# A change to a kernel

A Trainium2 kernel in Tile for eight cores. Each change is traced through the code before it is run; then its result is given, and at the end why.

## The inputs

From the reference program:

~~~python
kernel_name = 'mk_macaron_d1_jaxref_r8_867f2d'
_drawn_inputs = setup_float32
def setup_float32(seed: int=0):
    np.random.seed(seed)
    _w = jnp.asarray
    def _L0_attn_setup():
        import jax, jax.numpy as jnp
        import numpy as np
        B, L, D = (2, 256, 128)
        H, HD = (16, 64)
        LD = 32
        key = jax.random.key(0)
        ks = jax.random.split(key, 6)
        s = lambda fan_in: 1.0 / np.sqrt(fan_in)
        x_bld = jax.random.normal(ks[0], (B, L, D), dtype=jnp.float32)
        Wq = jax.random.normal(ks[1], (D, H, HD), dtype=jnp.float32) * s(D)
        Wkv_down = jax.random.normal(ks[2], (D, LD), dtype=jnp.float32) * s(D)
        Wk_up = jax.random.normal(ks[3], (LD, H, HD), dtype=jnp.float32) * s(LD)
        Wv_up = jax.random.normal(ks[4], (LD, H, HD), dtype=jnp.float32) * s(LD)
        Wout = jax.random.normal(ks[5], (H, HD, D), dtype=jnp.float32) * s(H * HD)
        return {'x_bld': x_bld, 'Wq': Wq, 'Wkv_down': Wkv_down, 'Wk_up': Wk_up, 'Wv_up': Wv_up, 'Wout': Wout}
    _L0_attn_in = _L0_attn_setup()
    def _L0_ffn_setup():
        import jax, jax.numpy as jnp
        import numpy as np
        INT4_QMAX = 7.0
        def simulate_quantize_int4(w):
            scale = jnp.max(jnp.abs(w)) / INT4_QMAX
            q = jnp.clip(jnp.round(w / scale), -8.0, 7.0)
            return q * scale
        key = jax.random.key(0)
        k_x, k_w, k_bias, k_a, k_b = jax.random.split(key, 5)
        d_in, features, rank = (128, 128, 16)
        x = jax.random.normal(k_x, (4, 1024, d_in), dtype=jnp.float32)
        kernel = jax.random.normal(k_w, (d_in, features), dtype=jnp.float32)
        bias = jax.random.normal(k_bias, (features,), dtype=jnp.float32)
        a = jax.random.normal(k_a, (d_in, rank), dtype=jnp.float32) * (1.0 / np.sqrt(d_in))
        b = jax.random.normal(k_b, (rank, features), dtype=jnp.float32) * 0.01
        return {'x': x, 'kernel': kernel, 'bias': bias, 'a': a, 'b': b}
    _L0_ffn_in = _L0_ffn_setup()
    _d = {'L0_attn_x_bld': _L0_attn_in['x_bld'], 'L0_attn_Wq': _L0_attn_in['Wq'], 'L0_attn_Wkv_down': _L0_attn_in['Wkv_down'], 'L0_attn_Wk_up': _L0_attn_in['Wk_up'], 'L0_attn_Wv_up': _L0_attn_in['Wv_up'], 'L0_attn_Wout': _L0_attn_in['Wout'], 'L0_ffn_kernel': _L0_ffn_in['kernel'], 'L0_ffn_bias': _L0_ffn_in['bias'], 'L0_ffn_a': _L0_ffn_in['a'], 'L0_ffn_b': _L0_ffn_in['b']}
    _x0 = _d['L0_attn_x_bld']
    _d['L0_attn_x_bld'] = jax.random.normal(jax.random.fold_in(jax.random.key(0), 1), (16, 512, 128), dtype=_x0.dtype)
    del _x0
    return _d
def setup_float32(seed=0):
    import zlib
    import numpy as np
    out = dict(_drawn_inputs(seed))
    spreads = {}
    factors = {'L0_ffn_a': 8.0, 'L0_ffn_b': 8.0}
    for name, (base, spread) in spreads.items():
        noise = np.random.default_rng([zlib.crc32(name.encode()), seed]).standard_normal(out[name].shape)
        drawn = base * np.exp(spread * noise) if base else spread * noise
        out[name] = jnp.asarray(drawn.astype(out[name].dtype))
    for name, factor in factors.items():
        out[name] = (out[name] * factor).astype(out[name].dtype)
    return out
def setup_inputs():
    return {k: jnp.asarray(v).astype(jnp.bfloat16) for k, v in setup_float32(0).items()}
~~~

## The kernel

This version passes the check below.

~~~python
import concourse.bass as bass
from concourse import mybir
from concourse.libnrt import PhysicalAddress, get_dma_mask_from_physical, logical_to_physical_core_id
BF = mybir.dt.bfloat16
F32 = mybir.dt.float32
ALU = mybir.AluOpType
ACTF = mybir.ActivationFunctionType
AX = mybir.AxisListType
NT = 8
MAGIC = 12582912.0
R7 = 0.14285714924335479736328125
def input_shard_spec():
    return {"L0_attn_x_bld": (("core_a", "core_b", "hbm"), None, None)}
def kernel(tc, ins, outs):
    nc = tc.nc
    out = outs[0]
    x = ins["L0_attn_x_bld"]
    Wq, Wkv = ins["L0_attn_Wq"], ins["L0_attn_Wkv_down"]
    Wk, Wv, Wo = ins["L0_attn_Wk_up"], ins["L0_attn_Wv_up"], ins["L0_attn_Wout"]
    kern, bias, la, lb = ins["L0_ffn_kernel"], ins["L0_ffn_bias"], ins["L0_ffn_a"], ins["L0_ffn_b"]
    V, S, G, PE = nc.vector, nc.scalar, nc.gpsimd, nc.tensor
    with tc.sbuf_pool(name="cst", bufs=1) as cst, \
         tc.sbuf_pool(name="wk", bufs=5) as wk, \
         tc.sbuf_pool(name="pp", bufs=6) as pp, \
         tc.sbuf_pool(name="fb", bufs=2) as fb, \
         tc.psum_pool(name="ps", bufs=2) as ps, \
         tc.psum_pool(name="py", bufs=2) as py, \
         tc.psum_pool(name="pm", bufs=2) as pm:
        def m_tile(shape, dt, name):
            return pm.tile(shape, dt, name=name, tag="m")
        x_sb = cst.tile([128, NT, 128], BF, name="x_sb")
        xv = x.rearrange("b (t p) d -> p (b t) d", p=128)
        kern_sb = cst.tile([128, 128], BF, name="kern_sb")
        wq_sb = cst.tile([128, 8, 128], BF, name="wq_sb")
        wk_sb = cst.tile([32, 8, 128], BF, name="wk_sb")
        a_sb = cst.tile([128, 16], BF, name="a_sb")
        b_sb = cst.tile([16, 128], BF, name="b_sb")
        wkv_sb = cst.tile([128, 32], BF, name="wkv_sb")
        bias_bc = cst.tile([128, 128], BF, name="bias_bc")
        wv_sb = cst.tile([32, 8, 128], BF, name="wv_sb")
        wo_sb = cst.tile([128, 8, 128], BF, name="wo_sb")
        nc.sync.dma_start(out=kern_sb[:], in_=kern[:, :])
        S.dma_start(out=x_sb[:, 0:4, :], in_=xv[:, 0:4, :])
        nc.sync.dma_start(out=a_sb[:], in_=la[:, :])
        S.dma_start(out=wk_sb[:], in_=Wk.rearrange("c (p two) k -> c p (two k)", two=2))
        S.preload_act_table_set("natural_log_exp_and_others")
        nc.sync.dma_start(out=b_sb[:], in_=lb[:, :])
        nc.sync.dma_start(out=wq_sb[:], in_=Wq.rearrange("d (p two) k -> d p (two k)", two=2))
        nc.sync.dma_start(out=wkv_sb[:], in_=Wkv[:, :])
        nc.sync.dma_start(out=bias_bc[:], in_=bias.rearrange("(o f) -> o f", o=1).to_broadcast((128, 128)))
        nc.sync.dma_start(out=x_sb[:, 4:8, :], in_=xv[:, 4:8, :])
        nc.sync.dma_start(out=wv_sb[:], in_=Wv.rearrange("c (p two) k -> c p (two k)", two=2))
        nc.sync.dma_start(out=wo_sb[:], in_=Wo.rearrange("(p two) k o -> (two k) p o", two=2))
        ones = cst.tile([128, 128], BF, name="ones")
        ident = cst.tile([128, 128], BF, name="ident")
        cen = cst.tile([128, 128], BF, name="cen")
        wkT = cst.tile([128, 8, 2, 32], BF, name="wkT")
        wkvZ = cst.tile([128, 640], BF, name="wkvZ")
        eps = cst.tile([128, 1], F32, name="eps")
        mhalf = cst.tile([128, 4], F32, name="mhalf")
        v1 = cst.tile([128, NT, 33], BF, name="v1")
        wvT = cst.tile([128, 8, 128], BF, name="wvT")
        recv = cst.tile([128, 8, NT, 128], BF, name="recv")
        warm = cst.tile([128, 512], BF, name="warm")
        recvx = cst.tile([128, 8, NT, 128], BF, name="recvx")
        recvf = cst.tile([1, 8, 1], F32, name="recvf")
        flag = cst.tile([1, 1], F32, name="flag")
        V.memset(warm[:], 0.0)
        V.memset(ones[:], 1.0)
        G.memset(cen[:], -1.0 / 128)
        G.affine_select(out=ident[:], in_=ones[:], pattern=[[-1, 128]], base=0, channel_multiplier=1,
                        compare_op=ALU.is_equal, fill=0.0)
        G.affine_select(out=cen[:], in_=cen[:], pattern=[[-1, 128]], base=0, channel_multiplier=1,
                        compare_op=ALU.not_equal, fill=127.0 / 128)
        V.memset(wkT[:], 0.0)
        V.memset(wkvZ[:], 0.0)
        V.memset(eps[:], 1e-5)
        V.memset(v1[:], 1.0)
        V.memset(mhalf[:], -0.5)
        G.memset(wvT[:], 0.0)
        G.memset(recv[:, :, 7, :], 0.0)
        x1 = cst.tile([128, NT, 128], BF, name="x1")
        xpb = cst.tile([128, NT, 128], F32, name="xpb")
        x1nT = cst.tile([128, NT, 128], BF, name="x1nT")
        xT = cst.tile([128, NT, 128], BF, name="xT")
        latZ = cst.tile([128, NT, 4, 128], BF, name="latZ")
        lat4 = cst.tile([128, NT, 128], BF, name="lat4")
        wkv4 = cst.tile([128, 4, 32], BF, name="wkv4")
        V.memset(latZ[:, 2:4, :, :], 0.0)
        G.memset(latZ[:, 4:8, :, :], 0.0)
        qT = cst.tile([128, 2, 4, 512], BF, name="qT")
        r_all = cst.tile([128, NT, 16], F32, name="r_all")
        weff = cst.tile([128, 128], BF, name="weff")
        wc = cst.tile([128, 128], BF, name="wc")
        hb = cst.tile([128, 128], BF, name="hb")
        wqk = cst.tile([128, 4, 128], BF, name="wqk")
        wvo = cst.tile([128, 4, 128], BF, name="wvo")
        yn_all = cst.tile([128, NT, 4, 4, 32], BF, name="yn_all")
        osb = cst.tile([128, NT, 128], BF, name="osb")
        def small(n):
            return cst.tile([128, 1], F32, name=n)
        def warm_up(n, cols=512):
            for _ in range(n):
                pz = py.tile([128, 512], F32, name="pz", tag="y")
                PE.matmul(pz[:, 0:cols], warm[:, 0:128], warm[:, 0:cols], start=True, stop=True)
        def stats(src, n, mv):
            st = wk.tile([128, 4, 6], F32, name="st")
            for i in range(n):
                V.bn_stats(out=st[:, i, :], in_=src[:, i, :])
            for i in range(n):
                V.bn_aggr(out=mv[:, i, :], in_=st[:, i, :])
        def rstd(mv, n, on_act):
            ve = wk.tile([128, 4], F32, name="ve")
            rs = wk.tile([128, 4], F32, name="rs")
            if on_act:
                S.activation(ve[:, 0:n], mv[:, 0:n, 1], ACTF.Ln, bias=eps[:])
                S.activation(rs[:, 0:n], ve[:, 0:n], ACTF.Exp, scale=-0.5)
            else:
                G.tensor_scalar(out=ve[:, 0:n], in0=mv[:, 0:n, 1], scalar1=1e-5, scalar2=None, op0=ALU.add)
                G.tensor_tensor(out=rs[:, 0:n], in0=ve[:, 0:n], in1=mhalf[:, 0:n], op=ALU.pow)
            return rs
        def new_mv():
            return wk.tile([128, 4, 2], F32, name="mv")
        def norm(src, mv, rs, i, dst):
            V.tensor_scalar(out=dst, in0=src, scalar1=mv[:, i, 0:1], scalar2=rs[:, i:i + 1],
                            op0=ALU.subtract, op1=ALU.mult)
        def ffn_psum(t, w, xt):
            pf = m_tile([128, 128], F32, "pf")
            PE.matmul(pf[:], xt, w[:], start=True, stop=True)
            return pf
        def put_x1(t, pf, rs):
            V.scalar_tensor_tensor(out=x1[:, t, :], in0=pf[:], scalar=rs, in1=xpb[:, t, :], op0=ALU.mult, op1=ALU.add)
        def q_half(t, h):
            pq = m_tile([128, 2, 128], F32, "pq")
            for i in range(2):
                PE.matmul(pq[:, i, :], wqk[:, 2 * h + i, :], x1nT[:, t, :], start=True, stop=True, skip_group_check=True)
            return pq
        def lat_half(t, h, pool=None):
            pl = m_tile([128, 2, 128], F32, "pl") if pool is None else pool.tile([128, 2, 128], F32, name="pl", tag="y")
            for i in range(2):
                j = 2 * h + i
                PE.matmul(pl[:, i, :], wkvZ[:, j * 128:j * 128 + 128], x1nT[:, t, :], start=True, stop=True,
                          skip_group_check=True)
            return pl
        def v_proj(t):
            pvv = m_tile([128, 32], F32, "pvv")
            PE.matmul(pvv[:], x1nT[:, t, :], wkv_sb[:], start=True, stop=True)
            V.tensor_copy(v1[:, t, 0:32], pvv[:])
        def q_cols(t):
            return qT[:, t // 4, :, (t % 4) * 128:(t % 4) * 128 + 128]
        def bias_add(t0, n):
            G.tensor_tensor(out=xpb[:, t0:t0 + n, :], in0=x_sb[:, t0:t0 + n, :],
                            in1=hb[:].unsqueeze(1).to_broadcast((128, n, 128)), op=ALU.add)
        def front1(t0):
            yield 1, 0.55
            ts = slice(t0, t0 + 2)
            c0 = (t0 - 4) * 128
            pf = m_tile([128, 2, 128], F32, "pf2")
            for i in range(2):
                PE.matmul(pf[:, i, :], xT[:, t0 + i, :], wc[:], start=(i == 0), stop=(i == 1), skip_group_check=True)
            for i in range(2):
                put_x1(t0 + i, pf[:, i, :], state["rs4"][:, t0 - 4 + i:t0 - 3 + i])
            if t0 == 6:
                state["x1"] = cc.remote_dma_broadcast_einops(recvx[:], x1[:], remote_sem=cc.sems[5],
                                                             repeat="R p t c -> S p R t c")
            yield 1, 0.6
            mv = new_mv()
            stats(x1[:, ts, :], 2, mv)
            rs = rstd(mv, 2, False)
            yield 3, 0.45
            xn = wk.tile([128, 2, 128], BF, name="xn4")
            for i in range(2):
                norm(x1[:, t0 + i, :], mv, rs, i, xn[:, i, :])
            yield 2, 0.2
            pt2 = m_tile([128, 2, 128], BF, "pt2")
            for i in range(2):
                PE.transpose(pt2[:, i, :], xn[:, i, :], ident[:])
            V.tensor_copy(x1nT[:, ts, :], pt2[:])
            yield 1, 0.33
            xf = x1nT[:, ts, :].rearrange("p t c -> p (t c)")
            pl = m_tile([128, 2, 128], F32, "pl4")
            PE.matmul(pl[:], wkv4[:].rearrange("p r c -> p (r c)"), xf, start=True, stop=True)
            V.tensor_copy(lat4[:, ts, :], pl[:])
            for j in range(4):
                nc.sync.dma_start(out=latZ[32 * j:32 * j + 32, ts, j, :], in_=lat4[32 * j:32 * j + 32, ts, :])
            for g in range(4):
                yield (1 if g % 2 == 0 else 0), 0.33
                pq = m_tile([128, 256], F32, "pq4")
                PE.matmul(pq[:], wqk[:, g, :], xf, start=True, stop=True)
                V.tensor_copy(qT[:, 1, g, c0:c0 + 256], pq[:])
            yield 1, 0.13
            pvv = m_tile([128, 2, 32], F32, "pvv4")
            for i in range(2):
                PE.matmul(pvv[:, i, :], x1nT[:, t0 + i, :], wkv_sb[:], start=(i == 0), stop=(i == 1), skip_group_check=True)
            V.tensor_copy(v1[:, ts, 0:32], pvv[:])
        def tail(ts):
            n, t0, last = len(ts), ts[0], ts[-1] == NT - 1
            ynT = wk.tile([128, 2, 4, 128], BF, name="ynT")
            for k, t in enumerate(ts):
                yield (2 if k == 0 else 1), 0.33
                pt = m_tile([128, 4, 128], BF, "pty")
                for g in range(4):
                    PE.transpose(pt[:, g, :], yn_all[:, t, g, :, :].rearrange("p a c -> p (a c)"), ident[:])
                V.tensor_copy(ynT[:, k, :, :], pt[:])
            yield 1, 0.35 + 0.28 * n
            po = m_tile([128, 2, 128], F32, "pox")
            for k, t in enumerate(ts):
                for g in range(4):
                    PE.matmul(po[:, k, :], ynT[:, k, g, :], wvo[:, g, :], start=(g == 0), stop=(g == 3),
                              skip_group_check=True)
            x2 = wk.tile([128, 2, 128], BF, name="x2")
            V.tensor_tensor(out=x2[:, 0:n, :], in0=po[:, 0:n, :], in1=x1[:, t0:t0 + n, :], op=ALU.add)
            mv = new_mv()
            stats(x2, n, mv)
            rs = rstd(mv, n, last)
            x2b = wk.tile([128, 2, 128], F32, name="x2b")
            hbb = hb[:].unsqueeze(1).to_broadcast((128, n, 128))
            if not last:
                G.tensor_tensor(out=x2b[:, 0:n, :], in0=x2[:, 0:n, :], in1=hbb, op=ALU.add)
            yield 1, 0.2
            pt3 = m_tile([128, 2, 128], BF, "pt3")
            for k in range(n):
                PE.transpose(pt3[:, k, :], x2[:, k, :], ident[:])
            xT3 = wk.tile([128, 2, 128], BF, name="xT3")
            V.tensor_copy(xT3[:, 0:n, :], pt3[:, 0:n, :])
            if last:
                V.tensor_tensor(out=x2b[:, 0:n, :], in0=x2[:, 0:n, :], in1=hbb, op=ALU.add)
            yield 2, 0.27 * n
            pf = m_tile([128, 2, 128], F32, "pf3")
            for k in range(n):
                PE.matmul(pf[:, k, :], xT3[:, k, :], wc[:], start=True, stop=True, skip_group_check=True)
            for k, t in enumerate(ts):
                V.scalar_tensor_tensor(out=osb[:, t, :], in0=pf[:, k, :], scalar=rs[:, k:k + 1], in1=x2b[:, k, :],
                                       op0=ALU.mult, op1=ALU.add)
            if last:
                return
            inc = cc.remote_dma_broadcast_einops(recv[:, :, t0:t0 + n, :], osb[:, t0:t0 + n, :],
                                                 remote_sem=cc.sems[t0 // 2], repeat="R p t c -> S p R t c")
            yield 3, 0.0
            cc.wait_inc(cc.sems[t0 // 2], inc, acquire=[recv[:, :, t0:t0 + n, :]])
            for t in ts:
                nc.sync.dma_start(out=ov[:, :, t, :], in_=recv[:, :, t, :])
        chunks = []
        for t in range(NT):
            for jp in range(2):
                kbs = [t % 4] + list(range(t % 4))
                for i, kb in enumerate(kbs):
                    chunks.append((t // 4, t % 4, jp, kb, i == 0, i == len(kbs) - 1))
        state = {}
        def emit_S(c):
            b, qt, jp, kb, first, last = c
            s = ps.tile([128, 2, 4, 128], F32, name="s")
            for jj in range(2):
                PE.matmul(s[:, jj, :, :], latZ[:, b * 4 + kb, jp * 2 + jj, :],
                          qT[:, b, :, qt * 128:qt * 128 + 128], start=True, stop=True)
            p = pp.tile([128, 2, 4, 128], BF, name="p")
            S.activation(p[:], s[:], ACTF.Exp, scale=0.125)
            if kb == qt:
                G.affine_select(out=p[:], in_=p[:], pattern=[[0, 8], [1, 128]], base=0, channel_multiplier=-1,
                                compare_op=ALU.is_ge, fill=0.0)
            return p
        def emit_AV(c, p):
            b, qt, jp, kb, first, last = c
            t = b * 4 + qt
            if first:
                state["y", t, jp] = py.tile([128, 4, 2, 33], F32, name="y")
            y, yn = state["y", t, jp], yn_all[:, t, :, :, :]
            for g in range(4):
                for jj in range(2):
                    PE.matmul(y[:, g, jj, :], p[:, jj, g, :], v1[:, b * 4 + kb, :],
                              start=first and g == 0 and jj == 0, stop=last and g == 3 and jj == 1,
                              skip_group_check=True)
            if last:
                rr = r_all[:, t, jp * 8:jp * 8 + 8].rearrange("p (g j) -> p g j", g=4)
                V.reciprocal(rr, y[:, :, :, 32])
                V.tensor_tensor(out=yn[:, :, jp * 2:jp * 2 + 2, :], in0=y[:, :, :, 0:32],
                                in1=rr.unsqueeze(3).to_broadcast((128, 4, 2, 32)), op=ALU.mult)
                if jp == 1:
                    if t in (1, 3, 5):
                        tasks.append(Task(tail((t - 1, t)), None))
                    elif t >= 6:
                        tasks.append(Task(tail((t,)), None))
        tasks = []
        clock = [0]
        class Task:
            def __init__(self, gen, tile, after=None):
                self.gen, self.tile, self.after, self.done, self.step = gen, tile, after, False, 0
                gap, self.cost = next(gen)
                self.ready = clock[0] + gap - 1
            def run(self):
                nxt = next(self.gen, None)
                self.step += 1
                if nxt is None:
                    self.done = True
                    tasks.remove(self)
                else:
                    self.ready, self.cost = clock[0] + nxt[0], nxt[1]
        def run_tasks(budget):
            left = 2
            for t in list(tasks):
                while (left and not t.done and t.ready <= clock[0] and (left == 2 or t.cost <= budget + 0.05)
                       and (t.after is None or t.after())):
                    budget -= t.cost
                    left -= 1
                    t.run()
        def need(t):
            for k in list(tasks):
                if k.tile is not None and k.tile <= t:
                    while not k.done:
                        k.run()
        ov = out.rearrange("(r b) (t p) d -> p r (b t) d", r=8, p=128)
        with tc.collective(replica_groups=[list(range(8))], shared_outs=[recv[:], recvx[:], recvf[:]], sems=7) as cc:
          with tc.manual_schedule(engines={mybir.EngineType.PE, mybir.EngineType.Activation, mybir.EngineType.DVE,
                                           mybir.EngineType.SP, mybir.EngineType.Pool}):
            amax = cst.tile([128, 1], BF, name="amax")
            warm_up(4)
            warm_up(1, 256)
            V.tensor_reduce(out=amax[:], in_=kern_sb[:], axis=AX.X, op=ALU.max, apply_absolute_value=True)
            pa = m_tile([1, 128], BF, "pa")
            PE.transpose(pa[:], amax[:], ident[:])
            gmax = cst.tile([1, 1], BF, name="gmax")
            V.tensor_reduce(out=gmax[:], in_=pa[:], axis=AX.X, op=ALU.max)
            warm_up(1)
            pg = m_tile([128, 1], F32, "pg")
            PE.matmul(pg[:], ones[0:1, :], gmax[:], start=True, stop=True)
            pat = m_tile([16, 128], BF, "pat")
            PE.transpose(pat[:], a_sb[:], ident[:])
            aT = cst.tile([16, 128], BF, name="aT")
            S.mul(aT[:], pat[:], 0.5)
            pk = ps.tile([128, 8, 32], BF, name="pk", tag="s")
            for i in range(8):
                PE.transpose(pk[:, i, :], wk_sb[:, i, :], ident[0:32, 0:32])
            S.copy(wkT[0:64, :, 0, :], pk[0:64, :, :])
            S.copy(wkT[64:128, :, 1, :], pk[64:128, :, :])
            ptx = m_tile([128, 3, 128], BF, "ptx3")
            for i in range(1, 4):
                PE.transpose(ptx[:, i - 1, :], x_sb[:, i, :], ident[:])
            warm_up(2, 256)
            rg, gm, s0, e0, e1, scale = small("rg"), small("gm"), small("s0"), small("e0"), small("e1"), small("scale")
            rinv, d0, d1, nd, hs = small("rinv"), small("d0"), small("d1"), small("nd"), small("hs")
            q0 = cst.tile([128, 128], F32, name="q0")
            q1 = cst.tile([128, 128], F32, name="q1")
            V.tensor_copy(gm[:], pg[:])
            V.reciprocal(rg[:], pg[:])
            V.tensor_scalar(out=s0[:], in0=gm[:], scalar1=R7, scalar2=None, op0=ALU.mult)
            V.tensor_scalar(out=rinv[:], in0=rg[:], scalar1=7.0, scalar2=None, op0=ALU.mult)
            V.scalar_tensor_tensor(out=e0[:], in0=s0[:], scalar=-8.0, in1=gm[:], op0=ALU.mult, op1=ALU.add)
            V.tensor_scalar(out=q0[:], in0=kern_sb[:], scalar1=rinv[:], scalar2=384.0, op0=ALU.mult, op1=ALU.add)
            V.tensor_tensor(out=e1[:], in0=e0[:], in1=s0[:], op=ALU.add)
            mv0 = new_mv()
            stats(x_sb[:, 0:1, :], 1, mv0)
            rs0 = rstd(mv0, 1, True)
            S.mul(hb[:], bias_bc[:], 0.5)
            xn0 = cst.tile([128, 128], BF, name="xn0")
            G.tensor_scalar(out=xn0[:], in0=x_sb[:, 0, :], scalar1=mv0[:, 0, 0:1], scalar2=rs0[:, 0:1],
                            op0=ALU.subtract, op1=ALU.mult)
            bias_add(0, 1)
            bias_add(1, 3)
            S.copy(xT[:, 1:4, :], ptx[:])
            wqT = cst.tile([128, 8, 128], BF, name="wqT")
            for half in range(2):
                pt = ps.tile([128, 4, 128], BF, name="ptq", tag="s")
                for i in range(4):
                    PE.transpose(pt[:, i, :], wq_sb[:, half * 4 + i, :], ident[:])
                S.copy(wqT[:, half * 4:half * 4 + 4, :], pt[:])
            V.scalar_tensor_tensor(out=scale[:], in0=e1[:], scalar=R7, in1=s0[:], op0=ALU.mult, op1=ALU.add)
            V.tensor_scalar(out=q0[:], in0=q0[:], scalar1=-384.0, scalar2=None, op0=ALU.add)
            V.scalar_tensor_tensor(out=d0[:], in0=scale[:], scalar=-8.0, in1=gm[:], op0=ALU.mult, op1=ALU.add)
            V.tensor_scalar(out=hs[:], in0=scale[:], scalar1=0.5, scalar2=None, op0=ALU.mult)
            V.tensor_tensor(out=d1[:], in0=d0[:], in1=scale[:], op=ALU.add)
            V.tensor_tensor(out=nd[:], in0=d1[:], in1=rg[:], op=ALU.mult)
            V.scalar_tensor_tensor(out=q1[:], in0=q0[:], scalar=nd[:], in1=q0[:], op0=ALU.mult, op1=ALU.add)
            warm_up(1, 256)
            pt0 = m_tile([128, 128], BF, "pt0")
            PE.transpose(pt0[:], xn0[:], ident[:])
            S.copy(xT[:, 0, :], pt0[:])
            pab = m_tile([128, 128], F32, "pab")
            PE.matmul(pab[:], aT[:], b_sb[:], start=True, stop=True)
            V.tensor_scalar(out=q1[:], in0=q1[:], scalar1=MAGIC, scalar2=-MAGIC, op0=ALU.add, op1=ALU.add)
            V.tensor_scalar(out=q1[:], in0=q1[:], scalar1=-8.0, scalar2=7.0, op0=ALU.max, op1=ALU.min)
            pw = ps.tile([128, 8, 64], F32, name="pw", tag="s")
            for i in range(8):
                PE.matmul(pw[:, i, :], wqT[:, i, :], wkT[:, i, :, :], start=(i == 0), stop=(i == 7), skip_group_check=True)
            S.copy(wqk[:], pw[:].rearrange("p (g i) c -> p g (i c)", g=4))
            V.scalar_tensor_tensor(out=weff[:], in0=q1[:], scalar=hs[:], in1=pab[:], op0=ALU.mult, op1=ALU.add)
            warm_up(2, 128)
            pf0 = ffn_psum(0, weff, xT[:, 0, :])
            pc = m_tile([128, 128], F32, "pc")
            PE.matmul(pc[:], cen[:], weff[:], start=True, stop=True)
            warm_up(3, 256)
            S.copy(wc[:], pc[:])
            mv1 = new_mv()
            st1 = wk.tile([128, 4, 6], F32, name="st")
            V.bn_stats(out=st1[:, 0, :], in_=x_sb[:, 1, :])
            V.bn_stats(out=st1[:, 1, :], in_=x_sb[:, 2, :])
            V.tensor_tensor(out=x1[:, 0, :], in0=pf0[:], in1=xpb[:, 0, :], op=ALU.add)
            V.bn_stats(out=st1[:, 2, :], in_=x_sb[:, 3, :])
            mva = new_mv()
            st2 = wk.tile([128, 4, 6], F32, name="st")
            V.bn_stats(out=st2[:, 0, :], in_=x1[:, 0, :])
            V.bn_aggr(out=mv1[:, 0, :], in_=st1[:, 0, :])
            V.bn_aggr(out=mva[:, 0, :], in_=st2[:, 0, :])
            V.bn_aggr(out=mv1[:, 1, :], in_=st1[:, 1, :])
            V.bn_aggr(out=mv1[:, 2, :], in_=st1[:, 2, :])
            mv4 = cst.tile([128, 4, 2], F32, name="mv4")
            st4 = cst.tile([128, 4, 6], F32, name="st4")
            rsa = rstd(mva, 1, True)
            rs1 = rstd(mv1, 3, True)
            pf = py.tile([128, 3, 128], F32, name="pf123", tag="y")
            for i in range(3):
                PE.matmul(pf[:, i, :], xT[:, 1 + i, :], wc[:], start=(i == 0), stop=(i == 2), skip_group_check=True)
            ptx4 = ps.tile([128, 4, 128], BF, name="ptx4", tag="s")
            for i in range(4):
                PE.transpose(ptx4[:, i, :], x_sb[:, 4 + i, :], ident[:])
            warm_up(3, 256)
            V.tensor_copy(wkvZ[:].rearrange("p (r z) -> p r z", z=160)[:, :, 0:32],
                          wkv_sb[:].unsqueeze(1).to_broadcast((128, 4, 32)))
            V.tensor_copy(wkv4[:], wkv_sb[:].unsqueeze(1).to_broadcast((128, 4, 32)))
            V.bn_stats(out=st4[:, 0, :], in_=x_sb[:, 4, :])
            xn2 = cst.tile([128, 4, 128], BF, name="xn2")
            norm(x1[:, 0, :], mva, rsa, 0, xn2[:, 0, :])
            V.bn_stats(out=st4[:, 1, :], in_=x_sb[:, 5, :])
            put_x1(1, pf[:, 0, :], rs1[:, 0:1])
            mvb = new_mv()
            stats(x1[:, 1:2, :], 1, mvb)
            V.bn_stats(out=st4[:, 2, :], in_=x_sb[:, 6, :])
            pt2 = m_tile([128, 128], BF, "pt2")
            PE.transpose(pt2[:], xn2[:, 0, :], ident[:])
            warm_up(2, 256)
            S.copy(x1nT[:, 0, :], pt2[:])
            S.copy(xT[:, 4:8, :], ptx4[:])
            put_x1(2, pf[:, 1, :], rs1[:, 1:2])
            pqs = [m_tile([128, 2, 128], F32, "pqs") for _ in range(2)]
            for g in range(4):
                PE.matmul(pqs[g // 2][:, g % 2, :], wqk[:, g, :], x1nT[:, 0, :],
                          start=(g % 2 == 0), stop=(g % 2 == 1), skip_group_check=True)
            pls = [ps.tile([128, 2, 128], F32, name="pls", tag="s") for _ in range(2)]
            for j in range(4):
                PE.matmul(pls[j // 2][:, j % 2, :], wkvZ[:, j * 128:j * 128 + 128], x1nT[:, 0, :],
                          start=(j % 2 == 0), stop=(j % 2 == 1), skip_group_check=True)
            warm_up(3, 256)
            S.copy(q_cols(0)[:, 0:2, :], pqs[0][:])
            V.tensor_copy(q_cols(0)[:, 2:4, :], pqs[1][:])
            S.copy(latZ[:, 0, 0:2, :], pls[0][:])
            V.tensor_copy(latZ[:, 0, 2:4, :], pls[1][:])
            rsb = rstd(mvb, 1, True)
            mv2 = new_mv()
            stats(x1[:, 2:3, :], 1, mv2)
            rs2 = rstd(mv2, 1, False)
            norm(x1[:, 1, :], mvb, rsb, 0, xn2[:, 1, :])
            p_0 = emit_S(chunks[0])
            p_1 = emit_S(chunks[1])
            pt2 = py.tile([128, 128], BF, name="pt2b", tag="y")
            PE.transpose(pt2[:], xn2[:, 1, :], ident[:])
            put_x1(3, pf[:, 2, :], rs1[:, 2:3])
            mvc = new_mv()
            stc = wk.tile([128, 4, 6], F32, name="st")
            V.bn_stats(out=stc[:, 0, :], in_=x1[:, 3, :])
            V.tensor_copy(x1nT[:, 1, :], pt2[:])
            V.bn_aggr(out=mvc[:, 0, :], in_=stc[:, 0, :])
            norm(x1[:, 2, :], mv2, rs2, 0, xn2[:, 2, :])
            pqh = [q_half(1, h) for h in range(2)]
            pls = [lat_half(1, h, py) for h in range(2)]
            for h in range(2):
                V.tensor_copy(q_cols(1)[:, 2 * h:2 * h + 2, :], pqh[h][:])
            S.copy(latZ[:, 1, 0:2, :], pls[0][:])
            pt2 = m_tile([128, 128], BF, "pt2")
            PE.transpose(pt2[:], xn2[:, 2, :], ident[:])
            V.tensor_copy(latZ[:, 1, 2:4, :], pls[1][:])
            V.tensor_copy(x1nT[:, 2, :], pt2[:])
            rsc = rstd(mvc, 1, True)
            def make_wvo():
                yield 1, 0.4
                pv = m_tile([128, 8, 32], BF, "pv")
                for i in range(8):
                    PE.transpose(pv[:, i, :], wv_sb[:, i, :], ident[0:32, 0:32])
                for par in range(2):
                    for hh in range(2):
                        V.tensor_copy(wvT[hh * 64:hh * 64 + 64, par::2, par * 64 + hh * 32:par * 64 + hh * 32 + 32],
                                      pv[hh * 64:hh * 64 + 64, par::2, :])
                for h in range(2):
                    yield 1, 0.33
                    po = m_tile([128, 2, 128], F32, "po")
                    for i in range(4):
                        PE.matmul(po[:, i // 2, :], wvT[:, 4 * h + i, :], wo_sb[:, 4 * h + i, :], start=(i == 0),
                                  stop=(i == 3), skip_group_check=True)
                    V.tensor_copy(wvo[:, 2 * h:2 * h + 2, :], po[:])
            def front0(t):
                if t == 3:
                    yield 1, 0.22
                    norm(x1[:, t, :], mvc, rsc, 0, xn2[:, t, :])
                    yield 1, 0.13
                    pt2 = m_tile([128, 128], BF, "pt2")
                    PE.transpose(pt2[:], xn2[:, t, :], ident[:])
                    V.tensor_copy(x1nT[:, t, :], pt2[:])
                else:
                    yield 1, 0.2
                pl = m_tile([128, 128], F32, "pl3")
                PE.matmul(pl[:], wkv4[:].rearrange("p r c -> p (r c)"), x1nT[:, t, :], start=True, stop=True)
                V.tensor_copy(lat4[:, t, :], pl[:])
                for j in range(4):
                    nc.sync.dma_start(out=latZ[32 * j:32 * j + 32, t, j, :], in_=lat4[32 * j:32 * j + 32, t, :])
                for h in range(2):
                    yield 1 - h, 0.33
                    V.tensor_copy(q_cols(t)[:, 2 * h:2 * h + 2, :], q_half(t, h)[:])
                yield 1, 0.1
                v_proj(t)
            clock[0] = 2
            f3 = Task(front0(3), 3, lambda: clock[0] > 3)
            f4 = Task(front1(4), 4, lambda: clock[0] > 5)
            f6 = Task(front1(6), 6, lambda: f4.step > 1)
            fw = Task(make_wvo(), None, lambda: f6.step > 1)
            tasks[:0] = [Task(front0(2), 2), f3, f4, f6, fw]
            pend = [(chunks[0], p_0), (chunks[1], p_1)]
            LAG = 3
            for i, c in enumerate(chunks):
                if i < 2:
                    continue
                clock[0] = i
                need(c[0] * 4 + c[1])
                p = emit_S(c)
                pend.append((c, p))
                budget = 1.0
                if i == 2:
                    v_proj(0)
                    v_proj(1)
                if i == 3:
                    V.bn_stats(out=st4[:, 3, :], in_=x_sb[:, 7, :])
                    for k in range(4):
                        V.bn_aggr(out=mv4[:, k, :], in_=st4[:, k, :])
                    state["rs4"] = rstd(mv4, 4, False)
                if i == 4:
                    bias_add(4, 2)
                if i == 7:
                    bias_add(6, 2)
                if len(pend) > LAG:
                    if pend[0][0][5]:
                        budget -= 0.45
                    emit_AV(*pend.pop(0))
                run_tasks(budget)
            while pend:
                clock[0] += 1
                emit_AV(*pend.pop(0))
                run_tasks(1.0)
            ok = cst.tile([128, NT, 16], F32, name="ok")
            okb = cst.tile([128, 128], BF, name="okb")
            G.tensor_scalar(out=ok[:], in0=r_all[:], scalar1=1e-20, scalar2=1e20, op0=ALU.max, op1=ALU.min)
            def check_rows():
                yield 2, 0.2
                V.tensor_tensor(out=okb[:], in0=ok[:].rearrange("p t h -> p (t h)"),
                                in1=r_all[:].rearrange("p t h -> p (t h)"), op=ALU.is_equal)
                yield 1, 0.2
                pn = m_tile([1, 128], F32, "pn")
                PE.matmul(pn[:], ones[:, 0:1], okb[:], start=True, stop=True)
                low = cst.tile([1, 1], F32, name="low")
                V.tensor_reduce(out=low[:], in_=pn[:], axis=AX.X, op=ALU.min)
                V.tensor_scalar(out=flag[:], in0=low[:], scalar1=127.5, scalar2=None, op0=ALU.is_lt)
                state["f"] = cc.remote_dma_broadcast_einops(recvf[:], flag[:], remote_sem=cc.sems[6],
                                                            repeat="R p c -> S p R c")
            tasks.append(Task(check_rows(), None))
            while tasks:
                clock[0] += 1
                run_tasks(1.0)
            for arm in tc.SwitchCoreId([mybir.EngineType.Pool], n=128):
                  rank = arm.logical % 8
                  root = logical_to_physical_core_id(arm.logical - rank, trn_type="TRN2")
                  me = arm.pa.phys
                  if rank:
                      pa = PhysicalAddress.from_phys(root)
                      cc.remote_dma(recv[:, rank, 7, :], osb[:, 7, :], remote_sem=cc.sems[4], pid=pa.pnc,
                                    routing_id=pa.rid, dma_engine_mask=get_dma_mask_from_physical(me, root))
                  else:
                      total = sum(bin(get_dma_mask_from_physical(
                          logical_to_physical_core_id(arm.logical + r, trn_type="TRN2"), me)).count("1")
                          for r in range(1, 8))
                      cc.wait_inc(cc.sems[4], total, acquire=[recv[:, 1:8, 7, :]])
            cc.wait_inc(cc.sems[5], state["x1"], acquire=[recvx[:]])
            cc.wait_inc(cc.sems[6], state["f"], acquire=[recvf[:]])
            nc.sync.dma_start(out=ov[:, 0, 7, :], in_=osb[:, 7, :])
            nc.sync.dma_start(out=ov[:, 1:8, 7, :], in_=recv[:, 1:8, 7, :])
            anyf = cst.tile([1, 1], mybir.dt.int32, name="anyf")
            V.tensor_reduce(out=anyf[:], in_=recvf[:], axis=AX.XY, op=ALU.max)
        def safe_attention():
            xv1 = recvx[:].rearrange("p r (b t) d -> p (r b) t d", b=2)
            fv = out.rearrange("b (t p) d -> p b t d", p=128)
            with tc.For_i(0, 16, 1) as bi:
                xb = fb.tile([128, 4, 128], BF, name="xb")
                V.tensor_copy(xb[:].unsqueeze(1), xv1[:, bass.ds(bi, 1), :, :])
                mv = new_mv()
                stats(xb, 4, mv)
                rs = rstd(mv, 4, False)
                fo = fb.tile([128, 4, 128], BF, name="fo")
                for t in range(4):
                    xn = fb.tile([128, 128], BF, name="xn")
                    norm(xb[:, t, :], mv, rs, t, xn[:])
                    pt = m_tile([128, 128], BF, "ptn")
                    PE.transpose(pt[:], xn[:], ident[:])
                    V.tensor_copy(x1nT[:, t, :], pt[:])
                    for h in range(2):
                        V.tensor_copy(q_cols(t)[:, 2 * h:2 * h + 2, :], q_half(t, h)[:])
                        V.tensor_copy(latZ[:, t, 2 * h:2 * h + 2, :], lat_half(t, h)[:])
                    v_proj(t)
                for t in range(4):
                    for h in range(16):
                        g, j = h // 4, h % 4
                        sp = ps.tile([128, 4, 128], F32, name="sp", tag="s")
                        PE.matmul(sp[:], q_cols(t)[:, g, :], latZ[:, 0:4, j, :], start=True, stop=True)
                        sc = fb.tile([128, 512], F32, name="sc")
                        S.mul(sc[:], sp[:].rearrange("p k c -> p (k c)"), 0.125)
                        G.affine_select(out=sc[:], in_=sc[:], pattern=[[-1, 512]], base=128 * t, channel_multiplier=1,
                                        compare_op=ALU.is_ge, fill=-3.3895313892515355e38)
                        nm = fb.tile([128, 1], F32, name="nm")
                        V.tensor_reduce(out=nm[:], in_=sc[:], axis=AX.X, op=ALU.max, negate=True)
                        pr = fb.tile([128, 4, 128], BF, name="pr")
                        S.activation(pr[:].rearrange("p k c -> p (k c)"), sc[:], ACTF.Exp, bias=nm[:])
                        pt = m_tile([128, 4, 128], BF, "ptp")
                        for k in range(4):
                            PE.transpose(pt[:, k, :], pr[:, k, :], ident[:])
                        prT = fb.tile([128, 4, 128], BF, name="prT")
                        V.tensor_copy(prT[:], pt[:])
                        yp = py.tile([128, 33], F32, name="yp", tag="y")
                        for k in range(4):
                            PE.matmul(yp[:], prT[:, k, :], v1[:, k, :], start=(k == 0), stop=(k == 3))
                        rd = fb.tile([128, 1], F32, name="rd")
                        V.reciprocal(rd[:], yp[:, 32:33])
                        V.tensor_scalar(out=yn_all[:, t, g, j, :], in0=yp[:, 0:32], scalar1=rd[:], scalar2=None, op0=ALU.mult)
                    pt = m_tile([128, 4, 128], BF, "pty")
                    for g in range(4):
                        PE.transpose(pt[:, g, :], yn_all[:, t, g, :, :].rearrange("p a c -> p (a c)"), ident[:])
                    ynT = fb.tile([128, 4, 128], BF, name="ynTf")
                    V.tensor_copy(ynT[:], pt[:])
                    po = m_tile([128, 128], F32, "pof")
                    for g in range(4):
                        PE.matmul(po[:], ynT[:, g, :], wvo[:, g, :], start=(g == 0), stop=(g == 3))
                    x2 = fb.tile([128, 1, 128], BF, name="x2f")
                    V.tensor_tensor(out=x2[:, 0, :], in0=po[:], in1=xb[:, t, :], op=ALU.add)
                    mv2 = new_mv()
                    stats(x2, 1, mv2)
                    rs2 = rstd(mv2, 1, False)
                    x2b = fb.tile([128, 128], F32, name="x2bf")
                    G.tensor_tensor(out=x2b[:], in0=x2[:, 0, :], in1=hb[:], op=ALU.add)
                    pt3 = m_tile([128, 128], BF, "pt3f")
                    PE.transpose(pt3[:], x2[:, 0, :], ident[:])
                    xT3 = fb.tile([128, 128], BF, name="xT3f")
                    V.tensor_copy(xT3[:], pt3[:])
                    pf = m_tile([128, 128], F32, "pff")
                    PE.matmul(pf[:], xT3[:], wc[:], start=True, stop=True)
                    V.scalar_tensor_tensor(out=fo[:, t, :], in0=pf[:], scalar=rs2[:, 0:1], in1=x2b[:], op0=ALU.mult, op1=ALU.add)
                nc.sync.dma_start(out=fv[:, bass.ds(bi, 1), :, :], in_=fo[:].unsqueeze(1))
        fr = nc.values_load(anyf[:], min_val=0, max_val=1)
        with tc.If(fr > 0):
            safe_attention()
~~~

## The check

Each version is built for the chip and then run in the instruction-level simulator with its race detector on. The run must end, and the outputs must be finite and agree with the reference within bounds. A version can fail by a data race, a semaphore race, a deadlock, NaN or inf, wrong values, a read of memory that it has not written, or a refusal by the build. The simulator fills memory that was never written with NaN and refuses most reads of bytes that still belong to an earlier tile. Tile gives a tile its slot at its first write; tiles of one tag take their slots in the order in which the code first writes them, while other ready work may be reordered; a deadlock over slots is found when the kernel is built.

## Change 1, to the kernel above

~~~diff
--- before.py
+++ after.py
@@ -236,7 +236,7 @@
                 return
             inc = cc.remote_dma_broadcast_einops(recv[:, :, t0:t0 + n, :], osb[:, t0:t0 + n, :],
                                                  remote_sem=cc.sems[t0 // 2], repeat="R p t c -> S p R t c")
-            yield 3, 0.0
+            yield 5, 0.0
             cc.wait_inc(cc.sems[t0 // 2], inc, acquire=[recv[:, :, t0:t0 + n, :]])
             for t in ts:
                 nc.sync.dma_start(out=ov[:, :, t, :], in_=recv[:, :, t, :])
@@ -276,7 +276,9 @@
                 V.tensor_tensor(out=yn[:, :, jp * 2:jp * 2 + 2, :], in0=y[:, :, :, 0:32],
                                 in1=rr.unsqueeze(3).to_broadcast((128, 4, 2, 32)), op=ALU.mult)
                 if jp == 1:
-                    if t in (1, 3, 5):
+                    if t == 1:
+                        tasks.insert(tasks.index(state["f6"]), Task(tail((0, 1)), None, lambda: state["fw"].done))
+                    elif t in (3, 5):
                         tasks.append(Task(tail((t - 1, t)), None))
                     elif t >= 6:
                         tasks.append(Task(tail((t,)), None))
@@ -479,7 +481,7 @@
                         V.tensor_copy(wvT[hh * 64:hh * 64 + 64, par::2, par * 64 + hh * 32:par * 64 + hh * 32 + 32],
                                       pv[hh * 64:hh * 64 + 64, par::2, :])
                 for h in range(2):
-                    yield 1, 0.33
+                    yield 3 - h, 0.33
                     po = m_tile([128, 2, 128], F32, "po")
                     for i in range(4):
                         PE.matmul(po[:, i // 2, :], wvT[:, 4 * h + i, :], wo_sb[:, 4 * h + i, :], start=(i == 0),
@@ -509,9 +511,12 @@
             f3 = Task(front0(3), 3, lambda: clock[0] > 3)
             f4 = Task(front1(4), 4, lambda: clock[0] > 5)
             f6 = Task(front1(6), 6, lambda: f4.step > 1)
-            fw = Task(make_wvo(), None, lambda: f6.step > 1)
-            tasks[:0] = [Task(front0(2), 2), f3, f4, f6, fw]
+            fw = Task(make_wvo(), None, lambda: f4.step > 1)
+            f2 = Task(front0(2), 2)
+            tasks[:0] = [f2, f3, f4, fw, f6]
+            state["f6"], state["fw"] = f6, fw
             pend = [(chunks[0], p_0), (chunks[1], p_1)]
+            f2.run()
             LAG = 3
             for i, c in enumerate(chunks):
                 if i < 2:
~~~

### Trace

1. The hunks in order.
 - Hunk 1: the last gap in `tail` goes from `yield 3, 0.0` to `yield 5, 0.0`, so `wait_inc` on `cc.sems[t0 // 2]` and the output DMAs from `recv` are issued later.
 - Hunk 2: the tail of tiles 0 and 1 is inserted before `f6`, gated on `state["fw"].done`. It touches `yn_all`, `wvo`, `osb[:, 0:2]`, `sems[0]` and the `wk` tags ynT, x2, mv, st, ve, rs, x2b, xT3.
 - Hunk 3: gaps in `make_wvo` become 3 and 2. Buffers: pool tag "m", `wvo`.
 - Hunk 4: `fw` is gated on `f4.step > 1` and listed before `f6`; `f2` is named; `state` gets keys "f6" and "fw"; `f2.run()` is issued once before the loop, writing `lat4[:, 2]`, `latZ[:, 2]` and one "m" tile.

2. Hunk 1. Could the later wait lose an increment or be dropped? The send stays before the yield and the wait after it in the same generator. `while tasks:` drains every generator with `clock[0] += 1`, so the wait is always emitted. The semaphores remain 0, 1, 2, 3 for tails (0,1), (2,3), (4,5), (6), 4 for tile 7, 5 for x1 and 6 for the flag, which makes the seven of `sems=7`. No index is shared by two sends.

3. Hunk 2, the names. `state["f6"], state["fw"] = f6, fw` precedes the loop, and `emit_AV` is first called at i=3. Tile 0 has chunks 0 and 1; tile 1 has 2 to 5. With `LAG = 3`, chunk k is popped at i=k+3, so chunk 5 is popped at i=8. `tasks.index(state["f6"])` would raise if `f6` were finished by then, so the schedule has to be run by hand.

4. Hunk 4, the early run. `f2.run()` at clock 2 executes `PE.matmul(pl[:], wkv4..., x1nT[:, t, :])` with t=2, then the copy to `lat4` and four DMAs. `wkv4` is written by `V.tensor_copy(wkv4[:], ...)` and `x1nT[:, 2, :]` by `V.tensor_copy(x1nT[:, 2, :], pt2[:])`, both earlier in the text. `latZ[:, 2:4]` was zeroed by the memset before the schedule. The "m" tiles before it, `pqh` and `pt2`, already have their copies emitted, so the two slots can be released. All three inputs exist under these names.

5. The schedule, first trips. After the early run `f2` has ready 3, cost 0.33.
 - i=2: nothing ready; `f3` needs clock above 3.
 - i=3: chunk 0 is last, budget 0.55; `f2` first q half; 0.22 left blocks the second. `rs4` is set here before `run_tasks`.
 - i=4: budget 0.55; `f2` second half, then `f3` norm at 0.22.
 - i=5: `f2` v_proj finishes it; `f3` transpose and lat.
 - i=6: `need(2)` finds `f2` gone; `f3` first half; `f4` cost 0.55 does not fit.
 - i=7: `bias_add(6, 2)`; `f3` second half; `f4` step 1 at 0.55, budget 0.67.
 - i=8: the tail is inserted, ready 8+2-1=9; `f3` finishes; `f4` at 0.6 does not fit in 0.45+0.05.
 At i=8 `f6` has not started, so `index` succeeds.

6. The middle trips.
 - i=9: `f4` step 2, then `fw` at 0.4 within 0.45; its next ready is 12.
 - i=10: `f4` and `fw` not ready, the tail is gated, `f6` step 1 runs and sends x1.
 - i=11: `f6` step 2.
 - i=12: `f4` norm, `fw` first `po`; next ready 14.
 - i=14: `f4` transpose, then `fw` second `po`, cost 0.33 against 0.35+0.05; `fw` done.
 - i=15: `f4`, then the tail's first transposes.
 Does the x1 broadcast see every x1 write? Tiles 4 and 5 were put at i=7, tiles 6 and 7 directly before the send at i=10. `xpb[:, 6:8]` came from i=7 and `rs4` from i=3. The broadcast reads finished values.

7. `wvo` before its reads. Tail (0,1) waits for `fw.done`. Tail (2,3) has no gate; its creation is at chunk 19, i=22, and `wvo` was wholly written in issue order at i=14. Later tails follow. Each read of `wvo` therefore has its writer earlier in program order, and Tile adds the semaphores.

8. Is `f6` starved by the inserted tail? `need(c[0] * 4 + c[1])` at i=26 (tile 6) runs `f6` to its end ignoring `after`. At i=20 `need(4)` finds `f4` already done. The scores of tiles 6 and 7 thus follow `latZ[:, 6:8]`, `qT` columns 256 to 511 and `v1[:, 6:8]`.

9. Slots of `wk`, 5 per tag. The order of `rs` after `rsc` is: `rs4`, `f4`'s, `f6`'s, then tails (0,1), (2,3), (4,5), (6), (7). The fifth allocation after `rs4` is that of tail (4,5), created only at chunk 25, i=28, while `rs4` is last read at i=10. `f6`'s `rs`, written at i=11, is read no later than i=26; five further allocations would be needed to reclaim its slot, and only those of two tails can come before. `rsc` and `mvc` are read at i=4, before the first `f4` allocation at i=9. A tail's `rs` would have to outlive five more, which the remaining list cannot supply before its read. `ynT`, `x2`, `x2b` and `xT3` each have exactly five users in all, so none reuses a slot inside the schedule.

10. PSUM tags. Each "m" tile of a step is written and evacuated between two yields, so reordering whole steps keeps two slots enough. "y" and "s" allocations keep their sequence from `emit_AV` and `emit_S`.

11. Can a blocked queue hang the cores? Tail (0,1) now issues its wait and its sync DMAs possibly before `f6`'s `latZ` DMAs on the same queue. Every core runs one identical order up to `SwitchCoreId`, and each send stands before its wait there. The send depends on nothing emitted after that wait, so the peers' sends proceed and the wait is met. The cost is time only. Which queue `wait_inc` occupies is not printed, yet the argument holds for any of them.

12. The arithmetic is untouched: the same operands, the same rounding, the same groups per tile. `f2.run()` and the moved tail use instructions that already exist, with unchanged shapes.

13. Weighing. The riskiest new access is tail (0,1) reading `wvo` ahead of `f6`, closed by `lambda: state["fw"].done`; the `index` lookup closes because `f6` is unstarted at i=8. No fault was met in slots, semaphores or written-before-read order. The forecast is a pass, with a residual doubt over the builder's handling of the remote waits.

Verdict before the run: it passes the check (chance of passing: 90 in 100).

### Result

The version passed the check.

## Why change 1 passed

A near version read memory that it had not written, or went out of bounds:

~~~text
concourse.bass_interp.WorkerFailure: Worker process crashed during simulation: 1 (exit code 1), 2 (exit code 1), 3 (exit code 1), 4 (exit code 1), 5 (exit code 1), 6 (exit code 1), 7 (exit code 1), 8 (exit code 1)
Worker 1 raised RuntimeError: Attempt to read data for sbuf tensor wvo_180 (id: 43) accessed memory that's uninitialized
(The other workers' errors are in this exception's `raised`, and on stderr.)
~~~

From that version to this one:

~~~diff
--- before.py
+++ after.py
@@ -237,5 +237,5 @@
             inc = cc.remote_dma_broadcast_einops(recv[:, :, t0:t0 + n, :], osb[:, t0:t0 + n, :],
                                                  remote_sem=cc.sems[t0 // 2], repeat="R p t c -> S p R t c")
-            yield 3, 0.0
+            yield 5, 0.0
             cc.wait_inc(cc.sems[t0 // 2], inc, acquire=[recv[:, :, t0:t0 + n, :]])
             for t in ts:
@@ -277,5 +277,7 @@
                                 in1=rr.unsqueeze(3).to_broadcast((128, 4, 2, 32)), op=ALU.mult)
                 if jp == 1:
-                    if t in (1, 3, 5):
+                    if t == 1:
+                        tasks.insert(tasks.index(state["f6"]), Task(tail((0, 1)), None, lambda: state["fw"].done))
+                    elif t in (3, 5):
                         tasks.append(Task(tail((t - 1, t)), None))
                     elif t >= 6:
@@ -510,7 +512,8 @@
             f4 = Task(front1(4), 4, lambda: clock[0] > 5)
             f6 = Task(front1(6), 6, lambda: f4.step > 1)
-            fw = Task(make_wvo(), None, lambda: f6.step > 1)
+            fw = Task(make_wvo(), None, lambda: f4.step > 1)
             f2 = Task(front0(2), 2)
-            tasks[:0] = [f2, f3, f4, f6, fw]
+            tasks[:0] = [f2, f3, f4, fw, f6]
+            state["f6"], state["fw"] = f6, fw
             pend = [(chunks[0], p_0), (chunks[1], p_1)]
             f2.run()
~~~

The weak point is the first read of `wvo`, in the tail of tiles 0 and 1. Nothing before the schedule writes `wvo`; only the last two steps of `make_wvo` do. The rule is in the code (emission order decides who writes first) and in the message (here the tail's matmuls may not read the unwritten bytes of `wvo`).

Here the tail is held by `lambda: state["fw"].done`. Traced by hand, `fw` runs at i=9, 12 and 14, and the tail's first transposes follow at i=15. The later tails carry no gate, but the next one is created at i=22.

The near version has no gate: `if t in (1, 3, 5)` appends the tail, and `fw` waits for `f6.step > 1`. By hand, the tail transposes at i=9 and i=10, and `fw` gets its first step at i=12, with the `3 - h` gap making it ready again only at i=15. At i=13 `f4`, `f6` and `fw` are all unready, so the tail's 0.91 step is the first pick, exempt from the budget, and its matmuls read `wvo`. That matches "sbuf tensor wvo_180 ... uninitialized".

In the starting kernel, equally ungated, `yield 1, 0.33` made `fw` ready at i=13; it took the first pick, and 0.91 did not fit in the 0.67 left. It finished at i=14.

On a chip. No chip run of this version is shown, and a pass in the simulator leaves that open.

The trace in hindsight. The forecast was right. Step 6 decided it, placing `fw`'s end at i=14 and the tail's first transposes at i=15; step 7 named the gate and found every write of `wvo` ahead of its reads. Step 11 is partly false: it supposes that `wait_inc` occupies some queue, and its "possibly before `f6`'s `latZ` DMAs" does not happen. By hand the tail sends at i=22, the 5 gap makes its last step ready at i=27, and `f6` issues its `latZ` DMAs at i=24. Recounted: seven semaphores, pops at k+3, creations at i=8, 22 and 28, five tails.

Step 11 left a builder line unseen ("Which queue wait_inc occupies is not printed"). The settled fact is that `cc.wait_inc` by default executes nothing and holds no engine; later accesses to the `acquire=` buffers wait. So the output DMAs that read `recv` wait, and every core issues its send ahead of them, so step 11's conclusion that the cores do not hang stands.

To carry over. When a hand-written task list is reordered or a task's gaps are lengthened, replay the picks with their budgets and check that each buffer's only writer is emitted before its first reader. An ungated reader whose cost exceeds the budget still runs when it is the first ready pick.
